# A change to a kernel

A Trainium2 kernel in raw Bass. Each change is traced through the code before it is run; then its result is given, and at the end why.

## The inputs

The reference program's inputs, by name, type and shape:

~~~text
x: float32 [16, 256, 256]
ctx_768: float32 [16, 256, 192]
g_xattn: float32 [1]
g_ffn: float32 [1]
L0_xattn_Wv: float32 [128, 256]
L0_xattn_bv: float32 [128]
L0_xattn_Wt: float32 [128, 192]
L0_xattn_bt: float32 [128]
L0_ffn_router_w: float32 [256, 16]
L0_ffn_expert_bias: float32 [16]
L0_ffn_shared_w1: float32 [1, 256, 1024]
L0_ffn_shared_w2: float32 [1, 256, 1024]
L0_ffn_shared_w3: float32 [1, 1024, 256]
L0_ffn_routed_w1: float32 [16, 256, 256]
L0_ffn_routed_w2: float32 [16, 256, 256]
L0_ffn_routed_w3: float32 [16, 256, 256]
~~~

## The kernel

This version passes the check below. Parts that the changes do not touch are left out, as marked.

~~~python
import concourse.bass as bass
from concourse import mybir
from contextlib import ExitStack
P = 128
def flamingo_block(nc, x, x_t, ctx_t, g_xattn, g_ffn, wv_t, bv, wt_t, bt, router_w, expert_bias,
                   shared_w1, shared_w2, shared_w3, routed_w1, routed_w2, routed_w3, out):
    F32, F16, I32, U32 = mybir.dt.float32, mybir.dt.float16, mybir.dt.int32, mybir.dt.uint32
    ALU = mybir.AluOpType
    ACT = mybir.ActivationFunctionType
    AX = mybir.AxisListType
    ds = bass.ds
    B, S, D = x.shape
    TOK = B * S
    NT = TOK // P
    CW = 512
    TPC = CW // P
    NC = TOK // CW
    KD = D // P
    TD = ctx_t.shape[0]
    KT = TD // 2
    H = wv_t.shape[1]
    E = router_w.shape[1]
    SH = shared_w1.shape[2]
    J = SH // P
    RH = routed_w1.shape[2]
    PARTS = 2
    PR = P // PARTS
    NRUN = -(-((2 * TOK + E * (PR - 1)) // PR) // PARTS)
    NRUN += NRUN % 2
    NBLK = -(-NRUN // 8) * 8
    NW = NBLK // 4
    NH = PARTS * NRUN
    NRING = 4
# ... lines 34 to 36 left out
    WSH = 2 * KD * SH + J * D
# ... lines 38 to 45 left out
    xtd = nc.dram_tensor("xtd", (NC * P, 2 * KD * CW), F16, kind="Internal").ap()
    yrow = nc.dram_tensor("yrow", (NRUN * P, D), F32, kind="Internal").ap()
    xrow_tiles = xrow.rearrange("(t p) d -> p t d", p=P)
    ctx = ExitStack()
    with ctx:
# ... lines 51 to 67 left out
        LOWS = ROWS16[:, 0:NRING * 4 * PR].rearrange("p (g i n) -> p g i n", g=NRING, i=4)
        HIGHS = ROWS16[:, NRING * 4 * PR:NRING * 4 * (PR + NH)].rearrange("p (g i n) -> p g i n", g=NRING, i=4)
        TABLE = ROWS[:, 4, 0:NH]
        XTB = sb("XTB", [P, 4, 2, KD, P], F16)
        GT = sb("GT", [P, 2, 2, RH // P, P], F16)
        ident = sb("ident", [P, P], F32)
        before = sb("before", [P, P], F32)
        ones = sb("ones", [P, P], F32)
        wv = sb("wv", [P, KD, H], F32)
        wt_all = sb("wt", [P, 2, H], F32)
        wt = wt_all[0:KT]
        rw = sb("rw", [P, KD, 2 * E], F32)
        LTS = sb("LTS", [P, P], F32)
        btc = sb("btc", [P, 1], F32)
        bias16 = sb("bias16", [P, E], F32)
        gates_in = sb("gates_in", [P, 2], F32)
# ... lines 84 to 101 left out
        tokid = sb("tokid", [P, NT], F32)
        row64 = sb("row64", [P, PR], F16)
        half64 = sb("half64", [P, NH], F16)
        lowf = sb("lowf", [P, 2, NT], F32)
        highf = sb("highf", [P, 2, NT], F32)
# ... lines 107 to 136 left out
        BVR = GT[:, :, :, :, :].rearrange("p a b k n -> p (a b k n)").bitcast(F32)[:, 0:H]
# ... lines 138 to 188 left out
        GATED = ((GS[:, 0, 0, :], GS[:, 0, 1, :]), (GS[:, 1, 0, :], GS[:, 1, 1, :]),
                 (wv[:, :, :].rearrange("p k h -> p (k h)").bitcast(F16),
                  wt_all[:, :, :].rearrange("p k h -> p (k h)").bitcast(F16)))
        ld_text = sem("ld_text")
        ld_small = sem("ld_small")
# ... lines 194 to 196 left out
        ld_bias = sem("ld_bias")
# ... lines 198 to 213 left out
        clip1_ready = sem("clip1_ready")
# ... lines 215 to 220 left out
        ld_xt = [sem(f"ld_xt{c}") for c in range(NC)]
# ... lines 222 to 245 left out
        rw_pad = sem("rw_pad")
        lt_mm = sem("lt_mm")
        lt_out = sem("lt_out")
        st_rows = sem("st_rows")
# ... lines 250 to 258 left out
        idx_ok = sem("idx_ok")
# ... lines 260 to 265 left out
        s_ghi = sem("s_ghi")
        s_glo = sem("s_glo")
        s_y = sem("s_y")
        s_glo0 = sem("s_glo0")
        s_base = sem("s_base")
        products = sem("products")
        bef_ready = sem("bef_ready")
        word_mm = sem("word_mm")
        ld_raw = [sem(f"ld_raw{i}") for i in range(E)]
        w_hi = sem("w_hi")
        w_lo = sem("w_lo")
        odd_w12 = sem("odd_w12")
        odd_w3 = sem("odd_w3")
        xg = [sem(f"xg{i}") for i in range(4)]
        b_tx = sem("b_tx")
        b_xhi = sem("b_xhi")
        b_xlo = sem("b_xlo")
        b_h = sem("b_h")
        b_sil = sem("b_sil")
        b_g = sem("b_g")
        b_tg = sem("b_tg")
        b_ghi = sem("b_ghi")
        b_glo = sem("b_glo")
        b_y = sem("b_y")
        b_yev = sem("b_yev")
        st_y = [sem(f"st_y{i}") for i in range(4)]
# ... lines 292 to 313 stand in the diff
        assert sum(TILES.values()) == NT
        def odd_half(w, b):
            e = (w >> (4 * (b % 4 + 2))) & (E - 1)
            return WR[:, :].rearrange("p (e h n) -> p e h n", e=E, h=2)[:, ds(e, 1), :, :]\
                .rearrange("p a h n -> p (a h) n")
        block = ctx.enter_context(nc.Block())
        @block.sync
        def _(sp):
            sp.dma_start(wt[:, :, :], wt_t.rearrange("(k p) h -> p k h", p=KT)).then_inc(ld_text, 16)
            sp.dma_start(btc[:, :], bt.rearrange("(p o) -> p o", o=1)).then_inc(ld_text, 16)
            xt_k = x_t.rearrange("(k p) n -> p k n", p=P)
            def load_xt(c):
# ... lines 326 to 352 stand in the diff
                for w, a in enumerate((routed_w1, routed_w2)):
                    sp.dma_start(at[:, :, w, :], a[e:e + 1, :, :].rearrange("e (k p) n -> p (e k) n", p=P))\
                        .then_inc(ld_raw[m], 16)
                sp.dma_start(raw[:, W3E:WE].rearrange("p (k n) -> p k n", n=D),
                             routed_w3[e:e + 1, :, :].rearrange("e (k p) n -> p (e k) n", p=P))\
                    .then_inc(ld_raw[m], 16)
            sp.wait_ge(t_mm, NC)
            for m in range(EARLY):
                load_raw(m)
            def store_chunk(c):
                sp.wait_ge(xl2, c + 1)
                sp.dma_start(xrow_tiles[:, ds(c * TPC, TPC), :], XL2).then_inc(st_rows, 16)
                sp.wait_ge(hl2, c + 1)
                sp.dma_start(xtd[ds(c * P, P), :], XHL.rearrange("p a k n -> p (a k n)")).then_inc(st_xt, 16)
            for c in (6, 7):
                sp.wait_ge(v_mm, c - 5)
                load_xt(c)
            with sp.Fori(0, 3) as c:
                store_chunk(c)
            sp.wait_ge(st_xt, 3 * 16)
            for u in range(2):
                sp.dma_start(XTC[:, u, :, :, :].rearrange("p a k n -> p (a k n)"),
                             xtd[u * P:(u + 1) * P, :]).then_inc(ld_xtc[u], 16)
            with sp.Fori(3, NC) as c:
                store_chunk(c)
            sp.wait_ge(st_rows, NC * 16)
            sp.wait_ge(st_xt, NC * 16)
            sp.wait_ge(added, 2 * NC)
            sp.wait_ge(r_mm, NC)
# ... lines 382 to 391 left out
            with sp.Fori(0, NRUN // 4) as i:
                for u in range(4):
                    store_block(i, u)
            for b in range(NRUN // 4 * 4, NRUN):
                store_block(b // 4, b % 4)
            for u in range(2):
                sp.wait_ge(s_h, (NCA + 1 + u) * J)
                sp.dma_start(XTC[:, u, :, :, :].rearrange("p a k n -> p (a k n)"),
                             xtd[(NC - 2 + u) * P:(NC - 1 + u) * P, :]).then_inc(ld_xtc[u], 16)
# ... lines 401 to 408 left out
            sp.wait_ge(st_out, (NC + 1) * 16)
# ... lines 410 to 412 left out
        def _(pool):
            pool.memset(rw[:, :, :], 0.0).then_inc(rw_pad, 1)
            pool.memset(ident[:, :], 0.0).then_inc(c_mem, 1)
            pool.memset(before[:, :], -1.0).then_inc(c_mem, 1)
            pool.memset(ones[:, :], 1.0)
            pool.iota(tokid[:, :], pattern=[[P, NT]], base=-(TOK // 2), channel_multiplier=1,
                      allow_small_or_imprecise_dtypes=True)
            pool.iota(row64[:, :], pattern=[[1, PR]], base=0, channel_multiplier=0,
                      allow_small_or_imprecise_dtypes=True)
            pool.iota(half64[:, :], pattern=[[PR, NH]], base=0, channel_multiplier=0,
# ... lines 423 to 428 left out
            pool.iota(row_iota[:, :], pattern=[[PR, PARTS]], base=0, channel_multiplier=PARTS * PR,
                      allow_small_or_imprecise_dtypes=True)
            pool.memset(pack[:, :], 0.0).then_inc(c_mem, 1)
            for k in range(6):
                pool.wait_ge(c_mem, 3 + k)
                pool.affine_select(out=pack[:, :], in_=pack[:, :], compare_op=ALU.not_equal, fill=float(E ** k),
                                   base=2 - k, pattern=[[-4, NW]], channel_multiplier=1).then_inc(c_mem, 1)
            pool.memset(SDROW, 0.0).then_inc(sdrow_zero, 1)
            pool.wait_ge(ld_small, NSMALL)
            pool.tensor_tensor(BV4, ident[:, 0:TPC].unsqueeze(2).to_broadcast([P, TPC, H]),
                               BVR.unsqueeze(1).to_broadcast([P, TPC, H]), ALU.mult).then_inc(bv4_ready, 1)
            def cut(c):
                pool.wait_ge(x2t, c * 2 + 2)
                pool.sem_inc(pool_apart, 1)
                pool.tensor_tensor(XHL[:, 1], X2T, XHL[:, 0], ALU.subtract).then_inc(hl2, 1)
            def add_attention(c):
                for u in range(2):
                    pool.wait_ge(cos_done, c * 2 + (u + 1))
                    xs = X[:, ds(c * TPC + 2 * u, 2), :]
                    pool.tensor_tensor(xs, xs, M[:, 2 * u:2 * u + 2, :], ALU.add).then_inc(added, 1)
            add_attention(0)
            with pool.Fori(1, NC - 2) as c:
                add_attention(c)
                cut(c - 1)
            add_attention(NC - 2)
            cut(NC - 3)
# ... lines 455 to 461 stand in the diff
                if n == 6:
# ... lines 463 to 470 stand in the diff
                    pool.wait_ge(b_tx, b - 3)
# ... lines 472 to 478 stand in the diff
                pool.wait_ge(st_y[u], blocks_in_slot(u) * 16)
            def bring(t):
                u = t % 4
                if t >= 4:
                    pool.wait_ge(cmb, 2 * (t - 3))
                for k in range(2):
                    pool.indirect_dma_start(out=YG[:, u, k, :], out_offset=None, in_=yrow,
                                            in_offset=bass.IndirectOffsetOnAxis(
                                                ap=posi[:, k, t:t + 1].bitcast(U32), axis=0))\
                        .then_inc(yg[u], 16)
            for t in range(NT):
                bring(t)
        @block.scalar
        def _(act):
            act.preload_act_table(ACT.Sqrt)
            act.wait_ge(ld_text, 32)
            def text(c):
                u = c % 2
                act.wait_ge(t_mm, c + 1)
                act.activation(TT[:, c * CW:(c + 1) * CW], bank[u][:, :], ACT.Identity, bias=btc[:, :])
                if c >= 2:
                    act.wait_ge(t_norm, c - 1)
                act.activation(SQT[:, u, :], bank[u][:, :], ACT.Square, bias=btc[:, :]).then_inc(t_sq, 1)
            def deviation1(i):
                tiles = slice(*NORM_TILES[i])
                act.wait_ge(ve1_ready, i + 1)
                act.activation(tmp1[:, tiles], var1[:, tiles], ACT.Sqrt).then_inc(sd1_ready, 1)
            def deviation_rows(i):
                act.wait_ge(sd_t, i + 1)
                for b, at, n in (((3, 0, 2 * P),), ((3, 2 * P, 2 * P), (4, 4 * P, 4 * P)))[i]:
                    last = act.activation(SDROW[0:TPC, at:at + n], bank[b][0:TPC, at % CW:at % CW + n], ACT.Copy)
                last.then_inc(sdrow_ready, 1)
# ... lines 511 to 538 left out
                        act.wait_ge(hl2, c)
                        act.wait_ge(st_xt, c * 16)
                    half = bank[3 + u][:, :].rearrange("p (k n) -> p k n", k=KD)
                    act.activation(X2T[:, :, u * D:(u + 1) * D], half, ACT.Copy).then_inc(x2f, 1)
                    act.activation(XHL[:, 0, :, u * D:(u + 1) * D], half, ACT.Copy).then_inc(x2t, 1)
            def logits(c, at, first=False):
                act.wait_ge(lt_mm, c + 1)
                if not first:
                    act.wait_ge(r_mm, c)
                act.activation(LTS[:, :], at, ACT.Copy).then_inc(lt_out, 1)
            def weights_hi(c):
                act.activation(WS[:, 0, ds(c * WP, WP)], SHST[:, ds(c * WP, WP)], ACT.Copy, scale=WSCALE)\
                    .then_inc(ws_hi, 1)
            def deviation(c):
                act.wait_ge(ve2_ready, c + 1)
                act.activation(sd2[:, :], ve2[:, :], ACT.Sqrt).then_inc(sd2_ready, 1)
            text(0)
            act.wait_ge(ld_small, NSMALL)
            act.activation(tg[:, :], gates_in[:, :], ACT.Tanh).then_inc(tanh_done, 1)
            text(1)
            deviation1(0)
            text(2)
            text(3)
            text(4)
            act.wait_ge(sdrow_zero, 1)
            deviation_rows(0)
# ... lines 565 to 579 stand in the diff
            weights_hi(1)
            scales(1)
            lag(0, True)
            lead_v(2)
            logits(0, bank[1][:, 0:P], True)
            lead_norm(2)
            deviation(1)
            weights_hi(2)
            with act.Fori(2, LAST) as c:
                scales(c)
                lag(c - 1)
                lead_v(c + 1)
                logits(c - 1, bank[1][:, 0:P])
                lead_norm(c + 1)
                deviation(c)
                weights_hi(c + 1)
            scales(LAST)
            lag(LAST - 1)
            def silu(n, j, first=False):
                a = j % 2
                act.wait_ge(s_h, n + 1)
                if not first:
                    act.wait_ge(s_g, n - 1)
                act.activation(SIL[:, a, :], HIDDEN[a][0][:, :], ACT.Silu, scale=1.0 / WSCALE).then_inc(s_sil, 1)
            def hidden_hi(n, j):
                a = j % 2
# ... lines 606 to 633 left out
            act.wait_ge(r_mm, NC)
# ... lines 635 to 637 left out
            for n in range(4, NSE):
                silu(n, n % J)
                hidden_hi(n, n % J)
                for p in range(half, half + CUTS[n]):
# ... lines 642 to 644 left out
                half += CUTS[n]
                if n % J == J - 1:
                    c = n // J
# ... lines 648 to 670 left out
            act.wait_ge(s_g, NSE)
# ... lines 672 to 675 left out
            for b in range(0, NRUN, 2):
# ... lines 677 to 686 left out
                if b + 4 < NRUN:
# ... lines 688 to 690 left out
            act.wait_ge(b_g, NRUN)
            for n in range(NSE, NC * J - 1):
                silu(n, n % J)
                hidden_hi(n, n % J)
            n, a = NC * J - 1, (J - 1) % 2
# ... lines 696 to 706 left out
        def _(dve):
# ... lines 708 to 712 left out
            def statistics(g):
                dve.wait_ge(ld_x[g], 16)
                for t in range(g * (NT // 4), (g + 1) * (NT // 4)):
                    last = dve.bn_stats(st[:, t, :], X[:, t, :])
                link1(last)
            def variances(i):
# ... lines 719 to 721 left out
                dve.tensor_scalar(gsum[:, tiles], gsum[:, tiles], 0.5, None, ALU.mult)
                link1(dve.tensor_scalar(var1[:, tiles], var1[:, tiles], 1.0 / D, LN_EPS, ALU.mult, ALU.add))
                link1(dve.tensor_tensor(rstd1[:, tiles], gsum[:, tiles], gsum[:, tiles], ALU.mult))
                dve.tensor_tensor(var1[:, tiles], var1[:, tiles], rstd1[:, tiles], ALU.add).then_inc(ve1_ready, 1)
            def inverse_deviations(i):
                tiles = slice(*NORM_TILES[i])
                dve.wait_ge(sd1_ready, i + 1)
                link1(dve.reciprocal(rstd1[:, tiles], tmp1[:, tiles]))
                dve.tensor_scalar(clip1[:, tiles], rstd1[:, tiles], INV_EPS, None, ALU.mult).then_inc(clip1_ready, 1)
# ... lines 731 to 737 left out
            def attend(c):
                for u in range(2):
                    dve.wait_ge(dot, c * 2 + (u + 1))
                    dve.wait_ge(m_ready, c * 2 + (u + 1))
                    for i in range(2):
                        last = dve.scalar_tensor_tensor(out=M[:, 2 * u + i, :], in0=M[:, 2 * u + i, :],
                                                        scalar=clip1[:, ds(c * TPC + (2 * u + i), 1)],
                                                        in1=bank[u][:, i * D:(i + 1) * D],
                                                        op0=ALU.min, op1=ALU.mult)
# ... lines 747 to 753 left out
                                            X[:, ds(c * TPC + (2 * u + i), 1), :].rearrange("p a n -> p (a n)"))
                last.then_inc(s2, 1)
            def deviations2(c):
                dve.wait_ge(s2, c + 1)
                dve.sem_inc(dve_apart, 1)
                for i in range(TPC):
                    last = dve.bn_aggr(mv2[:, i, :], st2[:, i, :])
                last.then_inc(s2_aggr, 1)
                dve.wait_ge(s2_aggr, c + 1)
                dve.tensor_scalar(ve2[:, :], mv2[:, :, 1], LN_EPS, None, ALU.add).then_inc(ve2_ready, 1)
            def normalise2(c, first=False):
                dve.wait_ge(sd2_ready, c + 1)
                dve.reciprocal(rs2[:, :], sd2[:, :]).then_inc(s2_rs, 1)
                dve.wait_ge(s2_rs, c + 1)
                if not first:
                    dve.wait_ge(t2, c * 2)
                    dve.wait_ge(st_rows, c * 16)
                for k in range(TPC):
                    last = dve.tensor_scalar(XL2[:, k, :],
                                             X[:, ds(c * TPC + k, 1), :].rearrange("p a n -> p (a n)"),
                                             mv2[:, k, 0:1], rs2[:, k:k + 1], ALU.subtract, ALU.mult)
                last.then_inc(xl2, 1)
            def weights_lo(c):
                dve.wait_ge(ws_hi, c + 1)
                dve.scalar_tensor_tensor(out=WS[:, 1, ds(c * WP, WP)], in0=SHST[:, ds(c * WP, WP)], scalar=WSCALE,
                                         in1=WS[:, 0, ds(c * WP, WP)], op0=ALU.mult, op1=ALU.subtract)\
# ... lines 780 to 786 stand in the diff
            for k in range(KD):
                last = dve.scalar_tensor_tensor(out=wv[:, k, :], in0=bank[6][:, 0:H], scalar=-1.0 / D, in1=wv[:, k, :],
# ... lines 789 to 809 stand in the diff
                statistics2(c)
                deviations2(c)
                inverse_norm(c + 1)
                normalise2(c)
            weights_lo(LAST - 1)
            attend(LAST - 1)
            statistics2(LAST - 1)
            deviations2(LAST - 1)
            inverse_norm(LAST)
            normalise2(LAST - 1)
            weights_lo(LAST)
            own = [0]
            def link(ins):
                own[0] += 1
                ins.then_inc(r, 1)
                dve.wait_ge(r, own[0])
            def over_tiles(a):
                return a.unsqueeze(1).to_broadcast([P, NT, E])
            def over_experts(a):
                return a.unsqueeze(2).to_broadcast([P, NT, E])
            def rows_flat(a):
                return a.rearrange("p a b -> p (a b)")
            def prepare():
                dve.memset(rows_flat(NEXT_E), 1.0)
                link(dve.memset(rows_flat(NEXT_T), 1.0))
# ... lines 835 to 841 stand in the diff
                link(dve.tensor_reduce(m1[:, :], SEL, AX.X, ALU.max))
                link(dve.tensor_tensor(EQ, SEL, over_experts(m1[:, :]), ALU.is_equal))
            def choose_lowest(k):
                link(dve.tensor_tensor_scan(out=rows_flat(RE), data0=rows_flat(NEXT_E), data1=rows_flat(EQ),
                                            initial=0.0, op0=ALU.mult, op1=ALU.add))
                link(dve.scalar_tensor_tensor(out=OH[k], in0=RE, scalar=1.0, in1=EQ,
                                              op0=ALU.is_equal, op1=ALU.mult))
            def exclude_first():
                link(dve.scalar_tensor_tensor(out=SEL, in0=OH[0], scalar=-1e30, in1=SEL,
                                              op0=ALU.mult, op1=ALU.add))
            def gates():
                dve.wait_ge(products, 1)
                for k, chosen in enumerate((SEL, RE)):
                    link(dve.tensor_reduce(gsum[:, :], chosen, AX.X, ALU.add))
                    link(dve.tensor_scalar(gate[:, k, :], gsum[:, :], tgs[:, :], None, ALU.mult))
            def sum_tiles():
                dve.wait_ge(rank, 2)
                link(dve.tensor_tensor_scan(out=rows_flat(INC), data0=rows_flat(NEXT_T), data1=bank[7][:, :],
                                            initial=0.0, op0=ALU.mult, op1=ALU.add))
            def sum_experts():
                link(dve.tensor_scalar(ni[:, :], INC[:, :, NT - 1], float(PR - 1), None, ALU.add))
                link(dve.tensor_scalar(bi[:, :], ni[:, :], PR.bit_length() - 1, None, ALU.arith_shift_right))
                link(dve.tensor_scalar(bf[:, :], bi[:, :], float(PR), None, ALU.mult))
                link(dve.tensor_tensor_scan(out=ea[:, :], data0=ones[:, 0:E], data1=bf[:, :],
                                            initial=0.0, op0=ALU.mult, op1=ALU.add))
                link(dve.tensor_tensor(base_row[:, :], ea[:, :], bf[:, :], ALU.subtract))
            def slots_of_all():
                link(dve.tensor_tensor(PB, INC, base_row[:, :].unsqueeze(2).to_broadcast([P, E, NT]), ALU.add))
                link(dve.tensor_tensor(rows_flat(PA), rows_flat(PB), bank[6][:, :], ALU.add))
            def slots_of_choice(k):
                link(dve.tensor_tensor(EQ, OH[k], PA.rearrange("p e t -> p t e"), ALU.mult))
                link(dve.tensor_reduce(POSF[:, k, :], EQ, AX.X, ALU.add))
            def table_slots():
                link(dve.tensor_copy(posi[:, :, :], POSF))
                link(dve.tensor_scalar(lowi[:, :, :], posi[:, :, :], PR - 1, None, ALU.bitwise_and))
                link(dve.tensor_copy(lowf[:, :, :], lowi[:, :, :]))
                link(dve.tensor_tensor(highf[:, :, :], POSF, lowf[:, :, :], ALU.subtract))
            def compare(g):
                if g == 0:
                    dve.wait_ge(c_table, 1)
                if g >= NRING:
# ... lines 883 to 891 stand in the diff
                dve.tensor_copy(TABLE, bank[7][:, 0:NH]).then_inc(folding, 1)
            def indices():
                dve.wait_ge(folded, 1)
                dve.tensor_scalar(idx[:, 0:NRUN], bank[7][:, NH:NH + NRUN], float(TOK // 2), None, ALU.add)\
                    .then_inc(idx_ok, 1)
            def block_experts():
                for s in range(PARTS):
                    last = dve.tensor_scalar(ended[:, s, :], ea[:, :], row_iota[:, s:s + 1], None, ALU.is_le)
                link(last)
                link(dve.tensor_reduce(bef[:, :], ended[:, :, :], AX.X, ALU.add))
                dve.tensor_scalar(bef[:, :], bef[:, :], float(E - 1), None, ALU.min).then_inc(bef_ready, 1)
            def block_words():
                dve.wait_ge(word_mm, 1)
                dve.tensor_copy(blk_word[:, :], bank[6][0:1, 0:PARTS * NW]).then_inc(routed_ok, 1)
            def add_shared(c, combined=None, steps=J):
                dve.wait_ge(s_y, c * J + steps)
                if combined is not None:
                    dve.wait_ge(cmb, combined)
                for k in range(TPC):
                    xs = X[:, ds(c * TPC + k, 1), :].rearrange("p a n -> p (a n)")
                    last = dve.scalar_tensor_tensor(out=xs, in0=SHARED_ROWS[k // 2][:, (k % 2) * D:(k % 2 + 1) * D],
                                                    scalar=tgs[:, :], in1=xs, op0=ALU.mult, op1=ALU.add)
                last.then_inc(s_base, 1)
            def add_routed(t, slot, count, chunks):
                dve.wait_ge(yg[slot], count)
                dve.wait_ge(s_base, chunks)
                xs = X[:, ds(t, 1), :].rearrange("p a n -> p (a n)")
                for k in range(2):
                    if k == 1:
                        dve.wait_ge(cmb, t * 2 + 1)
                    dve.scalar_tensor_tensor(out=xs, in0=YG[:, slot, k, :], scalar=gate[:, k, ds(t, 1)],
                                             in1=xs, op0=ALU.mult, op1=ALU.add).then_inc(cmb, 1)
            def gate_hidden(n, j, first=False, pool=None):
# ... lines 925 to 930 left out
                elif not first:
                    dve.wait_ge(s_glo, n - 1 if n - 2 < POOL_FROM else n - 1 - (POOL_TO - POOL_FROM))
                dve.scalar_tensor_tensor(out=G[:, a, :], in0=HIDDEN[a][1][:, :], scalar=1.0 / WSCALE,
                                         in1=SIL[:, a, :], op0=ALU.mult, op1=ALU.mult).then_inc(s_g, 1)
# ... lines 935 to 939 left out
            def routed_lo(m, h):
# ... lines 941 to 945 left out
                dve.scalar_tensor_tensor(out=WR[:, at + WE:at + WE + WH], in0=raw[:, h * WH:(h + 1) * WH],
                                         scalar=WSCALE, in1=WR[:, at:at + WH], op0=ALU.mult, op1=ALU.subtract)\
# ... lines 948 to 988 left out
            for n in range(J + 5, NSE):
                gate_hidden(n, n % J, pool=n - 1 - POOL_FROM if n - 2 < POOL_TO else None)
                if n == J + 6:
                    block_words()
                if n % J == 1:
                    add_shared(n // J - 1)
                if n < FIRST_GROUP + NG:
                    compare(n - FIRST_GROUP)
                if n == FIRST_GROUP + NG + 1:
                    table()
                if n == FIRST_GROUP + NG + 2:
                    indices()
                if n >= POOL_TO:
                    hidden_lo(n, n % J)
                for p in range(half, half + CUTS[n]):
                    routed_lo(p // 2, p % 2)
                half += CUTS[n]
# ... lines 1006 to 1009 left out
            def gated(b, u, first=False):
# ... lines 1011 to 1013 left out
                dve.scalar_tensor_tensor(out=G[:, u, 0:RH], in0=bank[u][:, RH:2 * RH], scalar=1.0 / WSCALE,
                                         in1=SIL[:, u, 0:RH], op0=ALU.mult, op1=ALU.mult).then_inc(b_g, 1)
# ... lines 1016 to 1036 left out
            for b in range(0, NRUN, 2):
                if b + 2 < NRUN:
# ... lines 1039 to 1043 left out
                if b + 2 < NRUN:
# ... lines 1045 to 1053 left out
                if b + 4 < NRUN:
                    x_lo(b + 4)
                    x_lo(b + 5)
            dve.wait_ge(b_tg, NRUN)
            gate_hidden(NSE, NSE % J)
            rows(NRUN - 2)
            hidden_lo(NSE, NSE % J)
            rows(NRUN - 1)
            done = 0
            for n in range(NSE + 1, NC * J - 1):
                gate_hidden(n, n % J)
                if n % J == 1:
                    add_shared(n // J - 1, combined=2 * done)
                hidden_lo(n, n % J)
                for t in range(done, done + TILES.get(n, 0)):
                    add_routed(t, t % 4, (t // 4 + 1) * 32, based((n - 1) // J - 1))
                done += TILES.get(n, 0)
            n, a = NC * J - 1, (J - 1) % 2
            dve.wait_ge(s_ghi, n - 1)
            for h in range(2):
                part = slice(h * HW, (h + 1) * HW)
                dve.wait_ge(s_sil, n + 1 + h)
                dve.scalar_tensor_tensor(out=G[:, a, part], in0=HIDDEN[a][1][:, part], scalar=1.0 / WSCALE,
                                         in1=SIL[:, a, part], op0=ALU.mult, op1=ALU.mult).then_inc(s_g, 1)
# ... lines 1078 to 1083 left out
            for h in range(2):
                dve.wait_ge(s_y, n + 1 + h)
                for k in (2 * h, 2 * h + 1):
                    xs = X[:, LAST * TPC + k, :]
                    last = dve.scalar_tensor_tensor(out=xs, in0=SHARED_ROWS[h][:, (k % 2) * D:(k % 2 + 1) * D],
                                                    scalar=tgs[:, :], in1=xs, op0=ALU.mult, op1=ALU.add)
                last.then_inc(s_base, 1)
        @block.tensor
        def _(pe):
            pe.wait_ge(ld_text, 32)
            pe.wait_ge(c_ready, 1)
            def t_norms(c):
                u = c % 2
                pe.wait_ge(t_sq, c + 1)
                for k in range(TPC):
                    last = pe.matmul(bank[2][:, c * TPC + k:c * TPC + k + 1], SQT[:, u, k * P:(k + 1) * P],
                                     ones[:, 0:1], start=True, stop=True)
# ... lines 1101 to 1113 left out
            def column_sums():
                for k in range(KD):
                    last = pe.matmul(bank[6][:, 0:H], ones[:, :], wv[:, k, :], start=(k == 0), stop=(k == KD - 1))
                last.then_inc(cs_mm, 1)
            def deviation_rows(i):
                pe.wait_ge(sd1_ready, i + 1)
                for c in ((0, 1), range(2, NC))[i]:
                    last = pe.transpose(bank[3 + c // 4][0:TPC, c % 4 * P:(c % 4 + 1) * P],
                                        tmp1[:, c * TPC:(c + 1) * TPC], ident[:, :])
                last.then_inc(sd_t, 1)
            def values(c, first=False):
# ... lines 1125 to 1130 left out
                for k in range(KD):
                    pe.matmul(bank[5][:, :], wv[:, k, :], XT[c % 6][:, k, :], start=(k == 0), stop=False,
# ... lines 1133 to 1138 left out
            def row_norms(c, first=False):
# ... lines 1140 to 1143 left out
                for i in range(TPC):
                    last = pe.matmul(bank[6][:, i * P:(i + 1) * P], rt[:, ds(c * TPC + i, 1)].to_broadcast([P, P]),
                                     ident[:, :], start=True, stop=True)
                last.then_inc(rb, 1)
            def v_norms(c, first=False):
                pe.wait_ge(v_sqr, c + 1)
                pe.wait_ge(t_sqrt, 1) if first else pe.wait_ge(vn_sq, c)
                for k in range(TPC):
                    last = pe.matmul(bank[2][:, k:k + 1], SQV[:, k * P:(k + 1) * P], ones[:, 0:1],
                                     start=True, stop=True)
                last.then_inc(n_mm, 1)
            def dots(c, first=False, logits=None):
                pe.wait_ge(v_sq, c + 1)
                for u in range(2):
                    if not first:
                        pe.wait_ge(cos_done, c * 2 + (u - 1))
                    if u == 1 and logits is not None:
                        pe.wait_ge(lt_out, logits + 1)
                    for i in range(2):
                        last = pe.matmul(bank[u][:, i * D:(i + 1) * D], VT[:, (2 * u + i) * P:(2 * u + i + 1) * P],
                                         TT[:, ds(c * CW + u * S, S)], start=True, stop=True)
                    last.then_inc(dot, 1)
            def transpose2(c):
                pe.wait_ge(xl2, c + 1)
                for u in range(2):
                    if c == 0:
                        pe.wait_ge(sdrow_ready, 2)
                    else:
                        pe.wait_ge(x2t, c * 2 + (u - 1))
                    for k in range(KD):
                        for i in range(2):
                            last = pe.transpose(bank[3 + u][:, k * D + i * P:k * D + (i + 1) * P],
# ... lines 1176 to 1181 stand in the diff
                        last = pe.matmul(at[32 * i:32 * i + 32, :], rw[:, k, :], X2T[:, k, i * P:(i + 1) * P],
                                         start=(k == 0), stop=(k == KD - 1), tile_position=(0, 32 * i))
                last.then_inc(lt_mm, 1)
            def router_rows(c):
                pe.wait_ge(lt_out, c + 1)
                pe.matmul(bank[7][:, ds(c * (TPC * E), TPC * E)], LTS[:, :],
                          ident[:, :].rearrange("p (i s) -> p i s", s=32)[:, :, 0:E],
                          start=True, stop=True).then_inc(r_mm, 1)
            text(0)
            text(1)
            pe.wait_ge(ld_small, NSMALL)
            column_sums()
            text(2)
            text(3)
            text(4)
            deviation_rows(0)
            text(5)
# ... lines 1199 to 1205 stand in the diff
            row_norms(0, True)
            values(1)
# ... lines 1208 to 1213 stand in the diff
            router(0, bank[1][:, 0:P])
            row_norms(2)
            v_norms(2)
            for c in range(2, LAST):
                router_rows(c - 2)
                dots(c, logits=c - 2)
                transpose2(c - 1)
                values(c + 1)
                pe.wait_ge(cos_done, c * 2 + 2)
                router(c - 1, bank[1][:, 0:P])
                row_norms(c + 1)
                v_norms(c + 1)
            dots(LAST, logits=LAST - 2)
            router_rows(LAST - 2)
            transpose2(LAST - 1)
            def ranks():
                pe.wait_ge(ohs_ready, 1)
                pe.matmul(bank[6][:, :], before[:, :], OHS.rearrange("p a b -> p (a b)"), start=True, stop=True)\
                    .then_inc(rank, 1)
                pe.wait_ge(sig, 1)
                pe.matmul(bank[7][:, :], ones[:, :], OHS.rearrange("p a b -> p (a b)"), start=True, stop=True)\
                    .then_inc(rank, 1)
            def sum_group(g):
                pe.wait_ge(compared, g + 1)
                for i in range(4):
                    half = slice((i % 2) * PR, (i % 2 + 1) * PR)
                    last = pe.matmul(bank[7][half, 0:NH], LOWS[:, g % NRING, i, :], HIGHS[:, g % NRING, i, :],
                                     start=(g == 0 and i < 2), stop=(g == NG - 1 and i >= 2),
                                     tile_position=(0, (i % 2) * PR), skip_group_check=True)
                last.then_inc(summed, 1)
            def fold():
                pe.wait_ge(folding, 1)
                by_part = TABLE.rearrange("p (b s) -> p b s", s=PARTS)
                for s in range(PARTS):
                    for k in range(PARTS):
                        last = pe.matmul(bank[7][s * PR:(s + 1) * PR, NH:NH + NRUN],
                                         ident[:, k * PR:(k + 1) * PR], by_part[:, :, s],
                                         start=(k == 0), stop=(k == PARTS - 1), tile_position=(0, s * PR),
# ... lines 1252 to 1274 left out
            def shared_rows(n, j, evacuated=None, half=None):
                a = j % 2
                if isinstance(n, int) and POOL_FROM <= n < POOL_TO:
                    pe.wait_ge(s_glo0, n + 1 - POOL_FROM)
                elif isinstance(n, int) and n < POOL_FROM:
                    pe.wait_ge(s_glo, n + 1)
                else:
                    pe.wait_ge(s_glo, n + (1 - (POOL_TO - POOL_FROM) + (half or 0)))
# ... lines 1283 to 1285 left out
                for i in range(TPC) if half is None else (2 * half, 2 * half + 1):
                    acc = SHARED_ROWS[i // 2][:, (i % 2) * D:(i % 2 + 1) * D]
                    for m, (gx, wx) in enumerate(((0, 0), (0, 1), (1, 0))):
                        last = pe.matmul(acc, GATED[n % 3][gx][:, i * P:(i + 1) * P], WS[:, wx, at:at + D],
                                         start=(n in (NSE, n - j) and m == 0 and i % 2 == 0),
                                         stop=((j == J - 1 or n == NSE - 1) and m == 2),
                                         skip_group_check=True)
                last.then_inc(s_y, 1)
            def late_rows(n):
                shared_rows(n, n % J, based(n // J - 1) if n % J == 0 and n > 0 else None)
            def steps(start, end, with_routing=False):
                for n in range(start, end):
                    c, j = n // J, n % J
                    hidden(n, c % 2, j, load=(c // 2 * 16 + 16) if j == 0 else None)
                    if with_routing and FIRST_GROUP + 1 <= n <= FIRST_GROUP + NG:
                        sum_group(n - FIRST_GROUP - 1)
                    if with_routing and n == FIRST_GROUP + NG + 2:
# ... lines 1303 to 1308 left out
            pe.wait_ge(ws_lo, NC)
            pe.wait_ge(v_sq, NC)
            pe.wait_ge(vn_sq, NC)
            hidden(0, 0, 0, first=True, load=16)
            pe.wait_ge(m_ready, 2 * NC)
            router(LAST - 1, bank[6][:, 0:P])
            pe.wait_ge(cos_done, 2 * NC)
# ... lines 1316 to 1321 left out
            pe.wait_ge(x2t, 2 * NC)
# ... lines 1323 to 1325 left out
            steps(4, NSE, with_routing=True)
            late_rows(NSE - 2)
            LAST_WORD = (NRUN - 1) // 4 * 4 - 2
# ... lines 1329 to 1342 left out
            def block_hidden(b, e):
# ... lines 1344 to 1348 left out
                for k in range(KD):
# ... lines 1350 to 1352 left out
                    for m, (xx, w) in enumerate(((0, hi), (0, lo), (1, hi))):
                        for s in range(PARTS):
                            part = slice(s * PR, (s + 1) * PR)
                            last = pe.matmul(bank[u][part, :], XTB[:, b % 4, xx, k, part], w[s],
                                             start=(k == 0 and m == 0), stop=(k == KD - 1 and m == 2),
                                             tile_position=(0, s * PR))
# ... lines 1359 to 1366 left out
            def block_rows(b, e):
# ... lines 1368 to 1372 left out
                for k in range(RH // P):
# ... lines 1374 to 1376 left out
                    for m, (gx, w) in enumerate(((0, hi), (0, lo), (1, hi))):
                        for s in range(PARTS):
                            part = slice(s * PR, (s + 1) * PR)
                            last = pe.matmul(YB[u][part, 0:D], GT[:, u, gx, k, part], w[s],
                                             start=(k == 0 and m == 0), stop=(k == RH // P - 1 and m == 2),
                                             tile_position=(0, s * PR))
                last.then_inc(b_y, 1)
            pe.wait_ge(s_g, NSE)
            block_transpose(0)
            late_rows(NSE - 1)
# ... lines 1387 to 1389 left out
            for b in range(0, NRUN, 2):
# ... lines 1391 to 1403 left out
                if b + 4 < NRUN:
                    block_transpose(b + 4)
                    block_transpose(b + 5)
            hidden(NSE, NCA % 2, EX)
            block_rows(NRUN - 2, es[NRUN - 2 - LAST_WORD])
            hidden(NSE + 1, NCA % 2, EX + 1)
            block_rows(NRUN - 1, es[NRUN - 1 - LAST_WORD])
            pe.wait_ge(b_yev, NRUN)
            steps(NSE + 2, NC * J)
            late_rows(NC * J - 2)
            for h in range(2):
                shared_rows(NC * J - 1, J - 1, half=h)
_INS = ["x", "x_t", "ctx_t", "g_xattn", "g_ffn", "wv_t", "bv", "wt_t", "bt", "router_w", "expert_bias",
        "shared_w1", "shared_w2", "shared_w3", "routed_w1", "routed_w2", "routed_w3"]
def kernel(x, ctx_768, g_xattn, g_ffn, L0_xattn_Wv, L0_xattn_bv, L0_xattn_Wt, L0_xattn_bt, L0_ffn_router_w,
# ... lines 1419 to 1425 left out
    given = [x, x.reshape(-1, x.shape[-1]).T, ctx_768.transpose(2, 0, 1).reshape(ctx_768.shape[2], -1), g_xattn, g_ffn,
# ... lines 1427 to 1439 left out
~~~

## The check

Each version is built for the chip and then run in the instruction-level simulator with its race detector on. The run must end, and the outputs must be finite and agree with the reference within bounds. A version can fail by a data race, a semaphore race, a deadlock, NaN or inf, wrong values, a read of memory that it has not written, or a refusal by the build. The simulator fills memory that was never written with NaN and refuses most reads of bytes that still belong to an earlier tile.

## Change 1, to the kernel above

~~~diff
--- before.py
+++ after.py
@@ -292,22 +292,23 @@
         yg = [sem(f"yg{i}") for i in range(4)]
         cmb = sem("cmb")
         st_out = sem("st_out")
-        NSMALL = 5 * 16
+        NSMALL = 4 * 16
         WP = WSH // NC
         LAST = NC - 1
         HW = CW // 2
         NORM_TILES = ((0, NT // 4), (NT // 4, NT))
         NCA = NC // 2
         NSA = NCA * J
-        POOL_FROM, POOL_TO = 2, 26
+        POOL_FROM = 2
         def blocks_in_slot(u):
             return (NRUN - u + 3) // 4
         FIRST_GROUP, NG = J + 2, NT // 2
         EX = 4
         NSE = NSA + EX
+        POOL_TO = NSE
         def based(c):
             return c + 1 if c < NCA else c + 2
-        CUTS = [0] * (J + 5) + [2, 1] * 10 + [1] * 2 + [0]
+        CUTS = [0] * (J + 4) + [1] * 14 + [2] * 9 + [0]
         assert len(CUTS) == NSE and sum(CUTS) == 2 * E
         FIRST, LEFT = NSE + 4, NC * J - 1 - (NSE + 4)
         TILES = {FIRST + q: (q + 1) * NT // LEFT - q * NT // LEFT for q in range(LEFT)}
@@ -326,27 +327,37 @@
                 sp.dma_start(XT[c % 6], xt_k[:, :, c * CW:(c + 1) * CW]).then_inc(ld_xt[c], 16)
             ctx_k = ctx_t.rearrange("(k p) n -> p k n", p=KT)
             q = TOK // 4
-            for i in range(4):
+            def load_ctx(i):
                 sp.dma_start(CTX[0:KT, :, i * q:(i + 1) * q], ctx_k[:, :, i * q:(i + 1) * q]).then_inc(ld_ctx[i], 16)
-                if i == 0:
-                    sp.dma_start(BVR, bv.partition_broadcast(P)).then_inc(ld_small, 16)
-                    sp.dma_start(gates_in[:, 0:1], g_xattn.partition_broadcast(P)).then_inc(ld_small, 16)
-                    sp.dma_start(gates_in[:, 1:2], g_ffn.partition_broadcast(P)).then_inc(ld_small, 16)
-                    sp.dma_start(wv[:, :, :], wv_t.rearrange("(k p) h -> p k h", p=P)).then_inc(ld_small, 16)
-                    sp.wait_ge(rw_pad, 1)
-                    sp.dma_start(rw[:, :, 0:E], router_w.rearrange("(k p) e -> p k e", p=P)).then_inc(ld_small, 16)
-                    sp.dma_start(bias16[:, :], expert_bias.partition_broadcast(P)).then_inc(ld_bias, 16)
+            def load_x(i):
                 sp.dma_start(X[:, i * (NT // 4):(i + 1) * (NT // 4), :],
                              x_tiles[:, i * (NT // 4):(i + 1) * (NT // 4), :]).then_inc(ld_x[i], 16)
-                if i < 3:
-                    load_xt(i)
-            for c in range(3, 6):
-                load_xt(c)
+            load_ctx(0)
+            sp.dma_start(BVR, bv.partition_broadcast(P)).then_inc(ld_small, 16)
+            sp.dma_start(gates_in[:, 0:1], g_xattn.partition_broadcast(P)).then_inc(ld_small, 16)
+            sp.dma_start(gates_in[:, 1:2], g_ffn.partition_broadcast(P)).then_inc(ld_small, 16)
+            sp.dma_start(wv[:, :, :], wv_t.rearrange("(k p) h -> p k h", p=P)).then_inc(ld_small, 16)
+            load_ctx(1)
+            sp.wait_ge(rw_pad, 1)
+            sp.dma_start(rw[:, :, 0:E], router_w.rearrange("(k p) e -> p k e", p=P)).then_inc(ld_bias, 16)
+            sp.dma_start(bias16[:, :], expert_bias.partition_broadcast(P)).then_inc(ld_bias, 16)
+            load_x(0)
+            load_ctx(2)
+            load_xt(0)
+            load_ctx(3)
+            load_x(1)
+            load_xt(1)
+            load_x(2)
+            load_x(3)
+            load_xt(2)
+            load_xt(3)
             for w, at in ((shared_w1, 0), (shared_w2, KD * SH)):
                 sp.dma_start(SHST[:, at:at + KD * SH].rearrange("p (k n) -> p k n", k=KD),
                              w[0].rearrange("(k p) n -> p k n", p=P)).then_inc(ld_shared, 16)
             sp.dma_start(SHST[:, W3S:WSH].rearrange("p (j n) -> p j n", j=J),
                          shared_w3[0].rearrange("(j p) n -> p j n", p=P)).then_inc(ld_shared, 16)
+            load_xt(4)
+            load_xt(5)
             def load_raw(m):
                 e, raw = CUT_ORDER[m]
                 at = raw[:, 0:W3E].rearrange("p (k w n) -> p k w n", k=KD, w=2)
@@ -455,7 +466,7 @@
             add_attention(NC - 1)
             cut(NC - 2)
             cut(NC - 1)
-            for n in range(POOL_FROM, POOL_TO):
+            def low_half(n):
                 pool.wait_ge(s_ghi, n + 1)
                 hi, lo = GATED[n % 3]
                 pool.tensor_tensor(lo, G[:, n % 2, :], hi, ALU.subtract).then_inc(s_glo0, 1)
@@ -463,8 +474,11 @@
                     pool.wait_ge(ohs_ready, 1)
                     pool.tensor_tensor(SEL, OH[0], SCS, ALU.mult)
                     pool.tensor_tensor(RE, OH[1], SCS, ALU.mult).then_inc(products, 1)
-            pool.wait_ge(idx_ok, 1)
-            pool.wait_ge(st_rows, NC * 16)
+                if n == FIRST_GROUP + NG + 4:
+                    pool.wait_ge(idx_ok, 1)
+                    pool.wait_ge(st_rows, NC * 16)
+                    for b in range(4):
+                        fetch(b)
             def fetch(b):
                 u = b % 4
                 if b >= 4:
@@ -472,7 +486,9 @@
                 pool.indirect_dma_start(out=XG[:, u, :], out_offset=None, in_=xrow,
                                         in_offset=bass.IndirectOffsetOnAxis(
                                             ap=idx[:, b:b + 1].bitcast(U32), axis=0)).then_inc(xg[u], 16)
-            for b in range(NRUN):
+            for n in range(POOL_FROM, POOL_TO):
+                low_half(n)
+            for b in range(4, NRUN):
                 fetch(b)
             pool.wait_ge(b_tx, NRUN)
             for u in range(4):
@@ -565,15 +581,15 @@
             text(5)
             lead_v(0, True)
             text(6)
-            deviation1(1)
             text(7)
-            deviation_rows(1)
             act.wait_ge(t_norm, NC)
             act.activation(tn[:, :], bank[2][:, 0:NT], ACT.Sqrt).then_inc(t_sqrt, 1)
             lead_norm(0, True)
+            deviation1(1)
             scales(0, True)
             lead_v(1)
             lead_norm(1)
+            deviation_rows(1)
             deviation(0)
             act.wait_ge(ld_shared, 48)
             weights_hi(0)
@@ -780,7 +796,6 @@
                     .then_inc(ws_lo, 1)
             statistics(0)
             variances(0)
-            statistics(1)
             dve.wait_ge(tanh_done, 1)
             dve.tensor_scalar(tgs[:, :], tg[:, 1:2], 1.0 / WSCALE, None, ALU.mult).then_inc(tgs_done, 1)
             dve.wait_ge(cs_mm, 1)
@@ -789,21 +804,22 @@
                                                 op0=ALU.mult, op1=ALU.add)
             last.then_inc(wv_ready, 1)
             inverse_deviations(0)
-            statistics(2)
-            statistics(3)
+            for g in range(1, 4):
+                statistics(g)
             variances(1)
-            inverse_deviations(1)
             dve.wait_ge(t_sqrt, 1)
             link1(dve.tensor_scalar(tn[:, :], tn[:, :], TINY, None, ALU.max))
             dve.reciprocal(rt[:, :], tn[:, :]).then_inc(rt_ready, 1)
             inverse_norm(0, True)
-            dve.wait_ge(clip1_ready, 2)
+            dve.wait_ge(clip1_ready, 1)
             attend(0)
+            inverse_deviations(1)
             statistics2(0)
             deviations2(0)
             inverse_norm(1)
             normalise2(0, True)
             weights_lo(0)
+            dve.wait_ge(clip1_ready, 2)
             with dve.Fori(1, LAST - 1) as c:
                 attend(c)
                 weights_lo(c)
@@ -835,7 +851,7 @@
                 dve.memset(NEXT_E[:, :, 0:1], 0.0)
                 link(dve.memset(NEXT_T[:, :, 0:1], 0.0))
             def selection_scores():
-                dve.wait_ge(ld_bias, 16)
+                dve.wait_ge(ld_bias, 32)
                 dve.wait_ge(sig, 1)
                 link(dve.tensor_tensor(SEL, SCS, over_tiles(bias16[:, :]), ALU.add))
             def choose(k):
@@ -883,9 +899,12 @@
                     dve.wait_ge(summed, g - NRING + 1)
                 for i in range(4):
                     t, k = 2 * g + i // 2, i % 2
-                    dve.tensor_scalar(LOWS[:, g % NRING, i, :], row64[:, :], lowf[:, k, t:t + 1], None, ALU.is_equal)
-                    last = dve.tensor_scalar(HIGHS[:, g % NRING, i, :], half64[:, :], highf[:, k, t:t + 1],
-                                             tokid[:, t:t + 1], ALU.is_equal, ALU.mult)
+                    dve.scalar_tensor_tensor(out=LOWS[:, g % NRING, i, :], in0=row64[:, :], scalar=lowf[:, k, t:t + 1],
+                                             in1=ones[:, 0:PR], op0=ALU.is_equal, op1=ALU.mult)
+                    last = dve.scalar_tensor_tensor(out=HIGHS[:, g % NRING, i, :], in0=half64[:, :],
+                                                    scalar=highf[:, k, t:t + 1],
+                                                    in1=tokid[:, t:t + 1].to_broadcast([P, NH]),
+                                                    op0=ALU.is_equal, op1=ALU.mult)
                 last.then_inc(compared, 1)
             def table():
                 dve.wait_ge(summed, NG)
@@ -1176,6 +1195,8 @@
                                                 XL2[:, 2 * u + i, k * P:(k + 1) * P], ident[:, :])
                     last.then_inc(t2, 1)
             def router(c, at):
+                if isinstance(c, int) and c == 0:
+                    pe.wait_ge(ld_bias, 32)
                 pe.wait_ge(x2f, c * 2 + 2)
                 for k in range(KD):
                     for i in range(TPC):
@@ -1199,7 +1220,6 @@
             values(0, True)
             text(6)
             text(7)
-            deviation_rows(1)
             t_norms(LAST)
             dots(0, True)
             v_norms(0, True)
@@ -1208,6 +1228,7 @@
             row_norms(1)
             v_norms(1)
             dots(1)
+            deviation_rows(1)
             values(2)
             transpose2(0)
             pe.wait_ge(cos_done, 4)
~~~

### Trace

1. Hunks in the diff's order.
 - Constants: NSMALL 5*16 to 4*16; POOL_TO 26 to NSE; CUTS reshaped.
 - sync: the loads are reordered; rw's DMA moves from ld_small to ld_bias.
 - pool: the low-half loop becomes `low_half(n)`; four fetches move inside it at n == FIRST_GROUP+NG+4.
 - scalar: deviation1(1) and deviation_rows(1) move later.
 - vector: statistics and inverse_deviations(1) move; the clip1_ready waits are split.
 - vector: selection_scores waits ld_bias 32; compare uses scalar_tensor_tensor with `ones` and a broadcast `tokid`.
 - tensor: router(0) waits ld_bias 32; deviation_rows(1) (banks 3 and 4) moves after dots(1).

2. Sizes. `for c in (6, 7)` together with text(7) gives NC = 8, so CW = 512 gives TOK = 4096 and NT = 32. NCA = 4, NSA = 4J and NSE = 4J+4. The old CUTS length is J+5+20+2+1 = J+28, and its assert makes that equal 4J+4, so J = 8 and NSE = 36. The old sum is 30+2 = 32 = 2E, so E = 16. Hence FIRST_GROUP = 10, NG = 16 and PR = 64.

3. Loads. ld_small now receives BVR, two gates and wv: 4*16 = 64 = NSMALL. Its printed waiters are Pool (BVR), ScalarE (gates_in) and TensorE (wv), all covered by those four. ld_bias receives rw and bias16: 32. Both printed waits ask for the full 32, so no partial count is trusted; the Trainium skill's DMA page says only the full count means the data landed. The rw readers begin with `router(0, bank[1][:, 0:P])`, an int 0, so its wait is emitted. Later routers follow on the same queue. `sp.wait_ge(rw_pad, 1)` still precedes the rw DMA. Closed.

4. Does the reordered sync queue block anything? The only wait among those loads is rw_pad, raised by Pool's first instruction. Every ld_ctx, ld_x and ld_xt index is still issued once. load_xt(4) and load_xt(5) write XT slots 4 and 5, whose second use is none of 6 or 7 (slots 0 and 1). Closed.

5. Startup order. DVE does statistics 1..3 and variances(1), raising ve1_ready to 2, before waiting on t_sqrt. ScalarE raises t_sqrt, runs lead_norm(0), then deviation1(1) waits ve1_ready 2: already on its way. attend(0) uses clip1 columns 0..3, and group 0 covers tiles 0..7, so clip1_ready 1 suffices. attend(1) would use tiles 4..7; the wait for 2 stands before that loop anyway. TensorE's dots(1) needs cos_done 1 and 2 from attend(0), which needs m_ready from scales(0), which no longer sits behind deviation_rows(1). TensorE then does deviation_rows(1) after sd1_ready 2; ScalarE reads banks 3 and 4 after `act.wait_ge(sd_t, i + 1)`; transpose2(0) waits sdrow_ready 2 before rewriting them. No cycle shows in these lines.

6. Could values(1) need SDROW's second part? deviation_rows(0) covers chunks 0 and 1 and the move is before values(2), so by data it does not. The wait itself is in left-out lines 1133 to 1138 and stays unsettled.

7. Pool range 2..35. gate_hidden(n) for n in 13..35 passes pool = n-3; low_half(n-2) is the (n-3)th s_glo0 increment, so the count fits, though the wait is left out. TensorE shared_rows(35) waits s_glo0 34, the last increment. shared_rows(36) waits s_glo 36+1-34 = 3: DVE's halves 0, 1 and 36. Right.

8. gate_hidden(36) passes no pool and waits s_glo >= 36-1-34 = 1, already true. Can it overwrite G[:, 0, :] while Pool reads it for n = 34? TensorE's late_rows(34) and late_rows(35) wait s_glo0 33 and 34 before the block loop. DVE reaches gate_hidden(36) only after `dve.wait_ge(b_tg, NRUN)`, which comes from that later TensorE work. Ordered.

9. Fetches at n = 30. low_half(30) needs s_ghi 31, so gate_hidden(30) on DVE, issued after indices() at n = 28. idx_ok is therefore already produced when Pool waits for it. `fetch` is defined before the loop calls low_half. The remaining fetches run b = 4..NRUN-1, so each block is fetched once, and the first four start no earlier in Pool's order than before. Closed.

10. compare. scalar_tensor_tensor has two SBUF tensor inputs starting at partition 0, so the quadrant hazard is absent. `ones[:, 0:PR]` is 64 of 128 columns; the tokid broadcast has NH columns, matching HIGHS. equal*1 and equal*tokid match the old values, and fp16 holds integers to 2048. `ones` is already read by DVE in sum_experts. Closed.

11. CUTS by hand. New: indices 0..11 are 0, 12..25 are 1, 26..34 are 2, 35 is 0. Sum 14+18 = 32, length 36: both asserts hold. ScalarE uses `for n in range(4, NSE)` with `range(half, half + CUTS[n])`, so it meets index 12 and covers 32 halves.

12. DVE uses `for n in range(J + 5, NSE)`, that is 13..35. Old CUTS had its first non-zero exactly at 13, so the loop took all 32. New CUTS has a 1 at index 12, outside it. The sum over 13..35 is 13+18 = 31. At n = 13 ScalarE is on p = 1 while DVE, from half = 0, takes p = 0. At n = 34 DVE takes p = 29 and 30; at 35 nothing. p = 31 never gets `routed_lo(15, 1)`.

13. Does anything else issue it? DVE's start of `half` and its steps before 13 lie in left-out lines 948 to 988, and 1006 to 1009 are left out too. No printed DVE line consumes CUTS[12]. The untouched passing code needed no cut before 13, since all those entries were zero. On the printed lines the low half of the last expert's second part is not made.

14. The consequence. routed_lo is the producer of WR's low halves, and w_lo is the evident counter of them (its increment is left out): 31 instead of 2E = 32. A consumer waiting for the full set, or for the last expert, on TensorE before the block matmuls would wait for ever; that wait is also left out. Without such a wait the low weights would be unwritten or stale, but a complete count is the natural guard.

15. Weighing. Loads, Pool range, early fetches and compare close on printed lines. The strongest finding is the mismatch between CUTS starting at 12 and the DVE loop starting at 13, which is the same on every schedule unless the left-out steps handle it. The values(1) wait is a second, weaker possibility, also a hang. Forecast: a deadlock on the missing low half of the routed weights.

Verdict before the run: it deadlocks (chance of passing: 36 in 100).

### Result

The version deadlocked.

~~~text
DeadlockException: Deadlock detected!
simulate(): machine quiescent with 5 timeline(s) still parked — deadlock:
  The program has branches, so an instruction said to be still to come may never run.
  Core 0: PE is stuck at I-7604 (TensorLoad, kernel.py:1351): w_lo (Sem213) is 31 and must be >= 32. Everything found on this core that adds to it has run; DVE I-4086 (TensorScalarPtr, kernel.py:965) is the last in program order.
  Core 0: ACT is stuck at I-1455 (EventSemaphore, just before kernel.py:676): w_lo (Sem213) is 31 and must be >= 32. Everything found on this core that adds to it has run; DVE I-4086 (TensorScalarPtr, kernel.py:965) is the last in program order.
  Core 0: PL is stuck at I-474 (RegisterMove, just before kernel.py:486): b_tx (Sem220) is 2 and must be >= 3. PE I-7692 (Matmult, kernel.py:1362) would add 1, but comes 41 instructions after I-7604, where PE is stuck; 69 more instructions would add to it.
  Core 0: SP is stuck at I-15035 (FusedRegOps, just before kernel.py:402): b_yev (Sem230) is 0 and must be >= 1. DVE I-4198 (TensorCopy, kernel.py:1044) would add 1, but comes 29 instructions after I-4128, where DVE is stuck; 71 more instructions would add to it.
  Core 0: DVE is stuck at I-4128 (RegisterAlu, just before kernel.py:1048): b_h (Sem223) is 0 and must be >= 1. PE I-7646 (Matmult, kernel.py:1377) would add 1, but comes 19 instructions after I-7604, where PE is stuck; 71 more instructions would add to it.
~~~

## Trying a fix

Steps 12 to 14 found this: PE at 1351 and ACT before 676 need w_lo 32 and have 31, the missing entry being CUTS[12]. The repair here puts all 2 * E cuts at 13 or later; CUTS serves both engines, so neither loop changes.

~~~diff
--- before.py
+++ after.py
@@ -309,5 +309,5 @@
         def based(c):
             return c + 1 if c < NCA else c + 2
-        CUTS = [0] * (J + 4) + [1] * 14 + [2] * 9 + [0]
+        CUTS = [0] * (J + 5) + [1] * 12 + [2] * 10 + [0]
         assert len(CUTS) == NSE and sum(CUTS) == 2 * E
         FIRST, LEFT = NSE + 4, NC * J - 1 - (NSE + 4)
~~~

The length is 13 + 12 + 10 + 1 = 36 and the sum 12 + 20 = 32, all inside 13 to 35, so both asserts hold and w_lo should reach 32. From n = 25 the cumulative counts equal those of change 1, and before that they trail by one at most. The block phase after this wait has hardly run, so a race or wrong value there could still show; that risk is moderate. Chance of passing: 84 in 100.

The patched version passed the check.

The run confirms the repair in the simulator's check; the patched version was not run on a chip. It cures the fault: the missing low half is now computed, and no wait is loosened. It gives up only the early cut at index 12, so ScalarE's cuts trail change 1 by one for n from 12 to 24. The assert on `sum(CUTS)` could also be narrowed to `sum(CUTS[J + 5:])`; that was not tried.

## Why change 1 failed

The rule comes from the code: a work table shared by two loops may be non-zero only at indices that both loops visit, unless steps outside the loop handle the other entries. The assert `sum(CUTS) == 2 * E` counts the whole list, so it cannot see an entry that one loop skips. Before the change, `[0] * (J + 5)` kept each entry below DVE's start at zero. A chip would hang too (not run): the missing increment belongs to an instruction that the program does not contain.

The trace in hindsight. The forecast was right, and step 12 decided it.

Step 13 rested on left-out DVE lines, and step 14 on an unprinted wait for the count of low halves. The message confirms both: no earlier DVE step supplies the missing half, and both PE and ACT wait for the full count.

Step 6 left open whether `values(1)` waits for the second part of SDROW. The result settles it: PE got as far as the routed blocks, and the patched version keeps the same move of `deviation_rows(1)`, so there is no hang there. The unseen wait of `gate_hidden` in step 7 is likewise unchanged in the patched version, which passes.

To carry over. When a per-step work table is reshaped, sum its entries over the index range of each loop that consumes it, not over the whole list, and compare that with the count the waits demand.
